# A change to a kernel

A Trainium2 kernel in raw Bass for eight cores. Each change is traced through the code before it is run; then its result is given, and at the end why.

## The inputs

From the reference program:

~~~python
kernel_name = 'mk_seq_preln_d1_jaxref_1024_db268a'
def setup_inputs(seed: int = 0):
    np.random.seed(seed)
    _w = jnp.asarray
    def _L0_attn_setup():
        import jax, jax.numpy as jnp
        import numpy as np
        NUM_HEADS = 1
        LN_EPS = 1e-05
        key = jax.random.key(seed)
        ks = jax.random.split(key, 4)
        B, L, D = (8, 4096, 1024)
        x = jax.random.normal(ks[0], (B, L, D), dtype=jnp.float32)
        qkv_w = jax.random.normal(ks[1], (3 * D, D), dtype=jnp.float32) * np.float32(np.sqrt(1.0 / D))
        qkv_b = jnp.zeros((3 * D,), dtype=jnp.float32)
        proj_w = jax.random.normal(ks[2], (D, D), dtype=jnp.float32) * np.float32(np.sqrt(1.0 / D))
        proj_b = jnp.zeros((D,), dtype=jnp.float32)
        return {'x': x, 'norm_w': jnp.ones((D,), dtype=jnp.float32), 'norm_b': jnp.zeros((D,), dtype=jnp.float32), 'qkv_w': qkv_w, 'qkv_b': qkv_b, 'proj_w': proj_w, 'proj_b': proj_b}
    _L0_attn_in = _L0_attn_setup()
    def _L0_ffn_setup():
        import jax, jax.numpy as jnp
        import numpy as np
        MANT_BITS = 8
        _PWL_X = jnp.linspace(-4.0, 4.0, 33, dtype=jnp.float32)
        _PWL_Y = 0.5 * _PWL_X * (1.0 + jax.lax.erf(_PWL_X / jnp.sqrt(jnp.float32(2.0))))
        def float2fix(x, mantissa_bits):
            s = jnp.float32(2.0 ** mantissa_bits)
            q = jnp.round(x * s) / s
            return x + jax.lax.stop_gradient(q - x)
        def pwlin_gelu_basic(x, mantissa_bits_in, mantissa_bits_out):
            xq = float2fix(x, mantissa_bits_in)
            y = jnp.interp(xq, _PWL_X, _PWL_Y)
            y = jnp.where(xq > 4.0, xq, jnp.where(xq < -4.0, jnp.float32(0.0), y))
            return float2fix(y, mantissa_bits_out)
        key = jax.random.key(seed)
        k_x, k_w1, k_b1, k_w2, k_b2 = jax.random.split(key, 5)
        dim, ff_dim = (1024, 4096)
        B, S = (32, 512)
        sc1 = 1.0 / np.sqrt(dim)
        sc2 = 1.0 / np.sqrt(ff_dim)
        return {'x': jax.random.normal(k_x, (B, S, dim), dtype=jnp.float32), 'w1': jax.random.uniform(k_w1, (dim, ff_dim), jnp.float32, -sc1, sc1), 'b1': jax.random.uniform(k_b1, (ff_dim,), jnp.float32, -sc1, sc1), 'w2': jax.random.uniform(k_w2, (ff_dim, dim), jnp.float32, -sc2, sc2), 'b2': jax.random.uniform(k_b2, (dim,), jnp.float32, -sc2, sc2)}
    _L0_ffn_in = _L0_ffn_setup()
    _d = {
        "L0_attn_x": _L0_attn_in["x"],
        "L0_attn_norm_w": _L0_attn_in["norm_w"],
        "L0_attn_norm_b": _L0_attn_in["norm_b"],
        "L0_attn_qkv_w": _L0_attn_in["qkv_w"],
        "L0_attn_qkv_b": _L0_attn_in["qkv_b"],
        "L0_attn_proj_w": _L0_attn_in["proj_w"],
        "L0_attn_proj_b": _L0_attn_in["proj_b"],
        "L0_ffn_w1": _L0_ffn_in["w1"],
        "L0_ffn_b1": _L0_ffn_in["b1"],
        "L0_ffn_w2": _L0_ffn_in["w2"],
        "L0_ffn_b2": _L0_ffn_in["b2"],
    }
    _x0 = _d["L0_attn_x"]
    _d["L0_attn_x"] = jax.random.normal(jax.random.fold_in(jax.random.key(seed), 1), (16, 2048, 1024), dtype=_x0.dtype)
    del _x0
    return _d
~~~

## The kernel

This version passes the check below. Parts that the changes do not touch are left out, as marked.

~~~python
import contextlib
import numpy as np
import ml_dtypes
import concourse.bass as bass
import concourse.mybir as mybir
from concourse.bass_utils import run_bass_kernel_spmd
F32 = mybir.dt.float32
BF16 = mybir.dt.bfloat16
I32 = mybir.dt.int32
AF = mybir.ActivationFunctionType
ALU = mybir.AluOpType
AX = mybir.AxisListType
T = 4096
TB = 2048
NB = 16
D = 1024
FF = 4096
NF = 32
LAG = 5
N_TOKENS = [[24], [25, 26], [27], [28, 29], [30], [31], [], [], []]
NX = 4
SCALE = float(np.float32(1.0) / np.float32(np.sqrt(np.float32(2048.0))))
EPS = 1e-5
BASE = 1152
CAP = 229344
OFF_Z = BASE
OFF_WQ = OFF_Z + 32768
OFF_WK = OFF_WQ + 16384
OFF_P = OFF_WK + 16384
OFF_GW = OFF_P + 16384
OFF_WV = OFF_GW + 16384
OFF_TM = OFF_WV + 16384
OFF_ZT = OFF_TM + 16384
OFF_N = OFF_ZT + 32768
OFF_EZ = OFF_N + 16384
OFF_RING = OFF_EZ + 4096
OFF_RB = OFF_RING + 6 * 4096
OFF_NW = OFF_RB + 4096
OFF_ROWS = OFF_NW + 4096
OFF_BVR = OFF_ROWS + 4096
OFF_SMALL = OFF_BVR + 2048
DTB = {F32: 4, BF16: 2, I32: 4}
LO = [0, 1, 2, 3]
HI = [4, 5, 6, 7]
XB = [LO, HI]
YB = [HI, LO]
G_GROUPS = [(0, 512, 1024, 0, 0), (1, 640, 1024, 1, 0), (7, 896, 1024, 1, 384), (2, 768, 1024, 2, 0),
            (6, 768, 1024, 2, 256), (3, 896, 1024, 3, 0), (5, 640, 1024, 3, 128), (3, 384, 896, 4, 0),
            (2, 256, 768, 5, 0), (4, 512, 1024, 6, 0), (1, 128, 640, 7, 0), (0, 0, 512, 8, 0)]
G_BANK = [[0, 1, 2, 3, 6, 5, 7, 4, 0], [2, 3, 1, 2, 3, 0, 1, 2, 3]]
G_ORDER = [0, 1, 2, 3, 4, 5, 6, 9, 7, 8, 10, 11]
G_SLOTS = [[0], [1, 2], [3, 4], [5, 6], [7], [8], [9], [10], [11]]
OUT0_SLOTS = {0: [0, 1], 1: [2], 2: [3], 3: [4], 4: [5], 6: [6], 7: [7], 8: [8]}
TR_PLACE = {7: (1, 0), 6: (2, 0), 5: (3, 0), 4: (0, 0), 3: (0, 512), 2: (3, 640), 1: (2, 768)}
RING_UNITS = ([("T", 0, k) for k in range(8)] + [("X", 1, t) for t in range(16)]
# ... lines 56 to 59 left out
UNIT = {unit: u for u, unit in enumerate(RING_UNITS)}
def h_bank(n):
    return 4 + (n % 4 if n < 32 else n % 2)
def build_program():
    nc = bass.Bass("TRN2", target_bir_lowering=False, dynamic_dma_scratch_size=1024)
    def din(name, shape, dtype=F32):
        return nc.dram_tensor(name, shape, dtype, kind="ExternalInput").ap()
    xs = din("xs", [T, D])
    xt_h = din("xt_h", [2, D, TB])
    wq_h = din("wq_h", [4, 128, 2048])
    wk_h = din("wk_h", [4, 128, 2048])
    wv_h = din("wv_h", [4, 128, 2048])
    p_h = din("p_h", [4, 128, 2048])
# ... lines 73 to 83 left out
    ys = nc.dram_tensor("ys", [T, D], F32, kind="ExternalOutput").ap()
    mscr = nc.dram_tensor("mscr", [2, TB], F32, kind="Internal").ap()
    z2scr = nc.dram_tensor("z2scr", [T, D], BF16, kind="Internal").ap()
    x1scr = nc.dram_tensor("x1scr", [T, D], F32, kind="Internal").ap()
    with contextlib.ExitStack() as stack:
        E = stack.enter_context
        def sb(name, shape, dtype, off):
            need = DTB[dtype]
            for s_ in shape[1:]:
                need *= s_
            assert off + need <= CAP, (name, off, need)
            return nc.alloc_sbuf_tensor_at(name, list(shape), dtype, offset=off)
        Z = sb("Z", [128, 16, 1024], BF16, OFF_Z)
        wq = sb("wq", [128, 8, 1024], BF16, OFF_WQ)
# ... lines 98 to 115 left out
        xin = [sb(f"xin{i}", [128, 1024], F32, xin_off[i]) for i in range(16)]
# ... lines 117 to 138 left out
        def small(name, shape, dtype=F32):
            need = DTB[dtype]
            for s_ in shape[1:]:
                need *= s_
            off = small_next[0]
            small_next[0] = off + (need + 31) // 32 * 32
            return sb(name, shape, dtype, off)
# ... lines 146 to 154 left out
        mv = small("mv", [128, 32, 2])
        sd = small("sd", [128, 32])
        sr = small("sr", [128, 32])
        nms = small("nms", [128, 32])
# ... lines 159 to 176 left out
        ceps2 = small("ceps2", [128, 1])
        c025 = small("c025", [128, 1])
        ones = small("ones", [128, 1])
        warm = small("warm", [128, 1])
        pf = E(nc.psum_tensor("pf", [128, 4096], F32))
        def bank(i, n=512, off=0):
            return pf[:, 512 * i + off:512 * i + off + n]
        def bank16(i):
            return pf[:, 512 * i:512 * (i + 1)].bitcast(BF16)
        names = ["d_const", "d_nwb", "d_nbb", "d_rows", "d_pb", "d_b2", "d_ms", "d_w2b", "d_half",
                 "pe_g", "pe_mt", "pe_tr", "pe_t1", "pe_sum", "pe_mv", "pe_s", "pe_m", "pe_n", "pe_rb", "pe_out",
                 "pe_h", "pe_y", "pe_o",
                 "v_set", "v_z", "v_mt", "v_bn", "v_st", "v_sr", "v_nms", "v_ap", "v_a12", "v_g", "v_t1", "v_sc", "v_col", "v_rows",
                 "v_max", "v_mb", "v_bv", "v_bvs", "v_bvr", "v_rc", "v_m", "v_n", "v_rb",
                 "v_x1", "v_bn2", "v_st2", "v_sr2", "v_bits", "v_ar", "v_d", "v_mul", "v_h", "v_u", "v_o",
                 "a_sd", "a_z", "a_sdx", "a_tr", "a_t1", "a_exp", "a_w", "a_m", "a_n", "a_tl", "a_sd2",
                 "a_z2", "a_k", "a_g", "a_i",
                 "g_acc", "g_ms", "g_nms2", "g_zt", "g_rb", "g_d", "g_b2"]
        S = {n: E(nc.semaphore(n)) for n in names}
        d_ring = [E(nc.semaphore(f"d_ring{i}")) for i in range(6)]
        d_x1st = [E(nc.semaphore(f"d_x1st{i}")) for i in range(4)]
        d_z2st = [E(nc.semaphore(f"d_z2st{i}")) for i in range(2)]
        d_z2cm = [E(nc.semaphore(f"d_z2cm{i}")) for i in range(2)]
        d_xh = [E(nc.semaphore(f"d_xh{i}")) for i in range(NX)]
        d_out = [E(nc.semaphore(f"d_out{i}")) for i in range(NX)]
        d_xin = [E(nc.semaphore(f"d_xin{i}")) for i in range(16)]
        d_mrow = [E(nc.semaphore(f"d_mrow{i}")) for i in range(4)]
        d_wq = [E(nc.semaphore(f"d_wq{i}")) for i in range(2)]
        d_wk = [E(nc.semaphore(f"d_wk{i}")) for i in range(2)]
        d_wv = [E(nc.semaphore(f"d_wv{i}")) for i in range(2)]
        d_p = [E(nc.semaphore(f"d_p{i}")) for i in range(2)]
        d_w1 = [E(nc.semaphore(f"d_w1{i}")) for i in range(8)]
        d_w2a = [E(nc.semaphore(f"d_w2a{i}")) for i in range(8)]
        def landed(eng, u):
            eng.wait_ge(d_ring[u % 6], 16 * (u // 6 + 1))
        def sync_program(s):
            def wait_slot(u):
                kind, b, i = RING_UNITS[u - 6]
                if kind == "T":
                    s.wait_ge(S["g_zt"], 16 * b + i + 1)
                elif kind == "X":
                    s.wait_ge(S["a_z"], 16 + i + 1)
                else:
                    s.wait_ge(S["a_tl"], 16 * b + i + 1)
            def load(u):
                if u >= 6:
                    wait_slot(u)
                kind, b, i = RING_UNITS[u]
                if kind == "T":
                    src = xt_h[b][128 * (i % 8):128 * (i % 8 + 1), 1024 * (i // 8):1024 * (i // 8 + 1)]
                else:
                    src = x_tile(16 * b + i)
                s.dma_start(out=ring[u % 6][:], in_=src).then_inc(d_ring[u % 6], 16)
            def store_means(b):
                s.wait_ge(S["v_mt"], b + 1)
                s.dma_start(out=mscr[b].rearrange("(t p) -> t p", p=128), in_=mt[:]).then_inc(S["d_ms"], 16)
            def load_mean_row(b, h):
                s.wait_ge(S["d_ms"], 16 * (b + 1))
                s.dma_start(out=mrow[2 * b + h][:],
                            in_=mscr[b, 1024 * h:1024 * (h + 1)].partition_broadcast(128)
                            ).then_inc(d_mrow[2 * b + h], 16)
            def load_bias_rows():
                s.dma_start(out=bqk[0:2, :], in_=bq2_h).then_inc(S["d_rows"], 16)
                s.dma_start(out=bqk[32:34, :], in_=bk2_h).then_inc(S["d_rows"], 16)
            def load_z2cm(c, js=range(8)):
                for j in js:
                    s.dma_start(out=z2cm[c % 2][:, j, :],
                                in_=z2scr[512 * c:512 * (c + 1), 128 * j:128 * (j + 1)],
                                transpose=True).then_inc(d_z2cm[c % 2], 16)
            def x_tile(g):
                return xs[128 * g:128 * (g + 1), :]
            s.dma_start(out=xin[0][:, 0:512], in_=xs[0:128, 0:512]).then_inc(d_xin[0], 16)
            s.dma_start(out=xin[0][:, 512:1024], in_=xs[0:128, 512:1024]).then_inc(S["d_half"], 16)
            for t in range(1, 16):
                s.dma_start(out=xin[t][:], in_=x_tile(t)).then_inc(d_xin[t], 16)
            s.dma_start(out=nwb[:], in_=nwb_h).then_inc(S["d_nwb"], 16)
            for dst, src in ((ident[:], ident_h), (cols[:], cols_h), (c2[:], c2_h)):
                s.dma_start(out=dst, in_=src).then_inc(S["d_const"], 16)
            s.wait_ge(d_wv[0], 32)
            s.dma_start(out=nbb[:], in_=nbb_h).then_inc(S["d_nbb"], 16)
            load_bias_rows()
            store_means(0)
            s.dma_start(out=rbb[:], in_=pbb_h).then_inc(S["d_pb"], 16)
            load_mean_row(0, 0)
            for u in range(UNIT["X", 1, 6]):
# ... lines 262 to 266 left out
            def store_z2(g):
                s.wait_ge(S["a_z2"], g + 1)
                s.dma_start(out=z2scr[128 * g:128 * (g + 1), :], in_=z2b[g % 2][:]).then_inc(d_z2st[g % 2], 16)
# ... lines 270 to 293 left out
            s.wait_ge(S["v_x1"], 16)
            s.dma_start(out=rbb[:], in_=pbb_h).then_inc(S["d_pb"], 16)
            for u in range(UNIT["T", 1, 6], UNIT["O", 1, 6]):
                load(u)
# ... lines 298 to 304 left out
            s.wait_ge(S["g_rb"], 32)
            s.dma_start(out=b2b[:], in_=b2b_h).then_inc(S["d_b2"], 16)
            s.wait_ge(S["a_tl"], 32)
            for i in range(4):
# ... lines 309 to 311 left out
            def half_tile(ap, c, k):
                r = 128 * (4 * c + k % 4)
                return ap[r:r + 128, 512 * (k // 4):512 * (k // 4 + 1)]
            def load_half(n):
                if n >= NX:
                    s.wait_ge(d_out[n % NX], 16 * (n // NX))
                s.dma_start(out=xh[n % NX][:], in_=half_tile(x1scr, n // 8, n % 8)).then_inc(d_xh[n % NX], 16)
# ... lines 319 to 332 left out
        def tensor_program(t):
            def g_mm(b, idx, tile, start, stop):
                row, c0, c1, gb_, off = G_GROUPS[idx]
                first = off == 0
                return t.matmul(bank(G_BANK[b][gb_], c1 - c0, off), Z[:, tile, 128 * row:128 * (row + 1)],
                                Z[:, tile, c0:c1], start=start, stop=stop, skip_group_check=not first)
            def transposes(b, j):
                if j == 7 or b == 1:
                    t.wait_ge(S["d_const"], 48)
                bk, off = TR_PLACE[j]
                out = bank16(bk)
                for i in range(j):
                    mm = t.transpose(out[:, off + 128 * i:off + 128 * (i + 1)], gm[:, i, 128 * j:128 * (j + 1)],
                                     ident[:])
                mm.then_inc(S["pe_tr"], 1)
            def col_sums(b, bk):
                t.wait_ge(S["g_acc"], 15 * (b + 1))
                for j in range(8):
                    mm = t.matmul(bank(bk, 1, j), acc[:, 128 * j:128 * (j + 1)], ones[:], start=True, stop=True)
                mm.then_inc(S["pe_sum"], 1)
            def mean_rows(b):
                t.wait_ge(S["g_ms"], 5 * (b + 1))
                for i in range(3):
                    mm = t.matmul(pf[0:16, 256:384], mpart[:, i, :], ident[:], start=(i == 0), stop=(i == 2),
                                  skip_group_check=True)
                mm.then_inc(S["pe_mt"], 1)
            def t1_tile(b, i):
                h, d = i // 8, 7 - i % 8 if b == 0 else i % 8
                if b == 0 and h == 0 and d < 7:
                    t.wait_ge(S["a_tr"], 7 - d)
                if i >= 4:
                    q = i - 4
                    t.wait_ge(S["v_t1"] if q % 2 else S["a_t1"], 8 * b + q // 2 + 1)
                for j in range(8):
                    if b == 0 and h == 0 and d == 7:
                        t.wait_ge(d_wq[j // 4], 32)
                    mm = t.matmul(bank(YB[b][3 - i % 4]), gm[:, j, 128 * d:128 * (d + 1)],
                                  wq[:, j, 512 * h:512 * (h + 1)], start=(j == 0), stop=(j == 7))
                mm.then_inc(S["pe_t1"], 1)
            def matvecs(b):
                t.wait_ge(S["v_col"], b + 1)
                o = 512 * XB[b][0]
                for j in range(8):
                    if b == 0 and j % 4 == 0:
                        t.wait_ge(d_wk[j // 4], 32)
                    for h in range(2):
                        t.matmul(pf[32 * h:32 * h + 2, o:o + 512], colq[:, j, :], wq[:, j, 512 * h:512 * (h + 1)],
# ... lines 380 to 401 left out
            def wait_m(b, i):
                t.wait_ge(S["v_m"] if i % 2 else S["a_m"], 8 * b + i // 2 + 1)
# ... lines 404 to 422 left out
            def wait_n_slot(b, s):
                if s in (8, 9):
                    t.wait_ge(S["v_rb"], 2 * b + s - 7)
                else:
                    j = s if s < 8 else s - 2
                    t.wait_ge(S["v_n"] if j % 2 else S["a_n"], 8 * b + j // 2 + 1)
            def n_stage(b):
# ... lines 430 to 432 left out
                for kt in range(8):
                    if b == 0 and kt % 4 == 0:
                        t.wait_ge(d_wv[kt // 4], 32)
                    wait_m(b, 2 * kt)
                    wait_m(b, 2 * kt + 1)
# ... lines 438 to 559 left out
            def w1_col(ft, j):
                o = 512 * (j % 2) + 128 * (ft % 4)
                return slice(o, o + 128)
            HALF1_BANKS = [6, 7]
            def y_tile(c, ft, tt):
                q, r = ft // 8, ft % 8
                return yt[:, r, q, tt, :] if c % 2 == 0 else yt[:, r, tt, q, :]
            def ffn1(c, ft):
                n = 32 * c + ft
                if n >= 34:
                    t.wait_ge(S["a_k"], n - 1)
                elif n >= 4:
                    t.wait_ge(S["a_k"], n - 3)
                if c == 0 and ft % 4 == 0:
                    t.wait_ge(d_w1[ft // 4], 32)
                for j in range(8):
                    mm = t.matmul(bank(h_bank(n)), w1[:, 4 * (ft // 4) + j // 2, w1_col(ft, j)],
                                  z2cm[c % 2][:, j, :], start=(j == 0), stop=(j == 7))
                mm.then_inc(S["pe_h"], 1)
# ... lines 579 to 590 left out
            def second_half(c, tt, r):
# ... lines 592 to 598 left out
                if c == 0 and tt == 0 and r == 0:
                    t.wait_ge(S["d_w2b"], 128)
                if tt == 0:
                    t.wait_ge(S["a_i"], 32 * c + 24 + r + 1)
# ... lines 603 to 639 left out
        def vector_program(v):
# ... lines 641 to 644 left out
            def stats(g):
                if g < 16:
                    v.wait_ge(d_xin[g], 16)
                    src = xin[g]
                else:
                    u = UNIT["X", 1, g - 16]
                    landed(v, u)
                    src = ring[u % 6]
                if g >= 2:
                    v.wait_ge(S["v_st"], g - 1)
                for h in range(2):
                    if g == 0 and h == 1:
                        v.wait_ge(S["d_half"], 16)
                    v.bn_stats(out=bn[g % 2][:, h, :], in_=src[:, 512 * h:512 * (h + 1)]
                               ).then_inc(S["v_bn"], 1)
                v.wait_ge(S["v_bn"], 2 * g + 2)
                v.bn_aggr(out=mv[:, g, :], in_=bn[g % 2][:]).then_inc(S["v_st"], 1)
            def finish_stats(g):
                v.wait_ge(S["a_sd"], g + 1)
                v.reciprocal(out=sr[:, g:g + 1], in_=sd[:, g:g + 1]).then_inc(S["v_sr"], 1)
                v.wait_ge(S["v_sr"], g + 1)
                v.tensor_scalar(out=nms[:, g:g + 1], in0=mv[:, g, 0:1], scalar1=sr[:, g:g + 1], scalar2=-1.0,
                                op0=ALU.mult, op1=ALU.mult).then_inc(S["v_nms"], 1)
            def mean_evict(b):
                v.wait_ge(S["pe_mt"], b + 1)
                if b == 1:
                    v.wait_ge(S["d_ms"], 16)
                v.tensor_copy(out=mt[:], in_=pf[0:16, 256:384]).then_inc(S["v_mt"], 1)
            def residual_scales(b):
                o = slice(16 * b, 16 * (b + 1))
                v.wait_ge(S["a_sdx"], b + 1)
                v.reciprocal(out=sx[:, o], in_=sdx[:, o]).then_inc(S["v_ap"], 1)
                v.wait_ge(S["v_ap"], b + 1)
                v.tensor_scalar(out=A1[:, o], in0=sx[:, o], scalar1=1.0, scalar2=None, op0=ALU.add)
                v.scalar_tensor_tensor(out=A2[:, o], in0=mv[:, o, 0], scalar=-1.0, in1=sx[:, o],
                                       op0=ALU.mult, op1=ALU.mult).then_inc(S["v_a12"], 1)
            def gram_evict(b, idx):
                row, c0, c1, gb_, off = G_GROUPS[idx]
                v.scalar_tensor_tensor(out=gm[:, row, c0:c1], in0=bank(G_BANK[b][gb_], c1 - c0, off),
                                       scalar=nwc[:, row:row + 1], in1=nwb[:, c0:c1],
                                       op0=ALU.mult, op1=ALU.mult).then_inc(S["v_g"], 1)
            def t1_evict(b, i):
                h, d = i // 8, 7 - i % 8 if b == 0 else i % 8
                if b == 1 and h == 0:
                    v.wait_ge(d_x1st[d // 2], 64)
                    v.wait_ge(S["a_z2"], 12 + d // 2 + 1)
                v.wait_ge(S["pe_t1"], 16 * b + i + 1)
                v.tensor_copy(out=t1m[:, d, 512 * h:512 * (h + 1)],
                              in_=bank(YB[b][3 - i % 4])).then_inc(S["v_t1"], 1)
            def columns(b, bk):
                v.wait_ge(S["pe_sum"], b + 1)
                if b == 0:
                    v.wait_ge(S["d_const"], 48)
                    for cc, k in ((colq, 1), (colk, 0)):
                        v.tensor_copy(out=cc[:, :, k], in_=nbc)
                else:
                    v.wait_ge(S["pe_mv"], 1)
                v.tensor_tensor(out=sc[:], in0=bank(bk, 8), in1=nwc, op=ALU.mult).then_inc(S["v_sc"], 1)
                v.wait_ge(S["v_sc"], b + 1)
                v.tensor_copy(out=colk[:, :, 1], in_=sc[:])
                v.scalar_tensor_tensor(out=colq[:, :, 0], in0=nbc, scalar=2048.0, in1=sc[:],
                                       op0=ALU.mult, op1=ALU.add).then_inc(S["v_col"], 1)
            def query_row(b, h, p):
                o = 512 * XB[b][0]
                v.scalar_tensor_tensor(out=rq[p:p + 2, 512 * h:512 * (h + 1)], in0=bqk[0:2, 512 * h:512 * (h + 1)],
                                       scalar=c2[:], in1=pf[32 * h:32 * h + 2, o:o + 512], op0=ALU.mult,
                                       op1=ALU.add).then_inc(S["v_rows"], 1)
            def key_row(b, h):
                o, p = 512 * XB[b][0], 64 + 32 * h
                v.tensor_tensor(out=rk[32 * h:32 * h + 2, 512 * h:512 * (h + 1)], in0=pf[p:p + 2, o:o + 512],
                                in1=bqk[32:34, 512 * h:512 * (h + 1)], op=ALU.add).then_inc(S["v_rows"], 1)
            def first_rows(b):
                v.wait_ge(S["d_rows"], 32 * (b + 1))
                if b == 1:
                    v.wait_ge(S["pe_s"], 8)
                    v.wait_ge(S["g_zt"], 16)
                v.wait_ge(S["pe_mv"], b + 1)
                query_row(b, 0, 0)
                query_row(b, 0, 32)
                key_row(b, 0)
                key_row(b, 1)
            def last_rows(b):
                query_row(b, 1, 0)
                query_row(b, 1, 32)
            def softmax_tile(b, qt, between):
                n = 8 * b + qt
                pair = YB[b][2 * (qt % 2)]
                v.wait_ge(S["pe_s"], n + 1)
                v.reduce_max(out=mx[:, n:n + 1], in_=pf[:, 512 * pair:512 * pair + 1024],
                             axis=AX.X).then_inc(S["v_max"], 1)
                v.wait_ge(S["v_max"], n + 1)
                v.tensor_scalar(out=mxb[:, n:n + 1], in0=mx[:, n:n + 1], scalar1=-SCALE, scalar2=None,
                                op0=ALU.mult).then_inc(S["v_mb"], 1)
                between()
                v.wait_ge(S["a_exp"], n + 1)
                v.reciprocal(out=rc[:, n:n + 1], in_=su[:, n:n + 1]).then_inc(S["v_rc"], 1)
            def bias_v(j):
                v.wait_ge(d_wv[j // 4], 32)
                if j == 0:
                    v.wait_ge(S["d_nbb"], 16)
                else:
                    v.wait_ge(S["v_bv"], j)
                v.scalar_tensor_tensor(out=junk[:], in0=wv[:, j, :], scalar=1.0, in1=nbb[:], op0=ALU.mult,
                                       op1=ALU.mult, accum_out=bvn[:, j:j + 1]).then_inc(S["v_bv"], 1)
            def bias_v_rows():
                v.wait_ge(S["v_bv"], 8)
                v.tensor_tensor(out=bvs[:], in0=bvn[:], in1=bvc, op=ALU.add).then_inc(S["v_bvs"], 1)
                v.wait_ge(S["v_bvs"], 1)
                for j in range(8):
                    v.tensor_scalar(out=bvr[:, j, :], in0=ident[:], scalar1=0.0, scalar2=bvs[:, j:j + 1],
                                    op0=ALU.mult, op1=ALU.add).then_inc(S["v_bvr"], 1)
            def m_evict(b, i):
                v.wait_ge(S["pe_m"], 16 * b + i + 1)
                v.tensor_copy(out=mm_[:, i // 2, 512 * (i % 2):512 * (i % 2 + 1)],
                              in_=bank((XB[b] + YB[b])[i % 8])).then_inc(S["v_m"], 1)
            def n_evict(b, i):
                s = i if i < 8 else i + 2
                v.wait_ge(S["pe_n"], 16 * b + i + 1)
                if i == 1:
                    v.wait_ge(S["g_zt"], 8 if b == 0 else 32)
                v.tensor_scalar(out=nn[:, i // 2, 512 * (i % 2):512 * (i % 2 + 1)],
                                in0=bank((XB[b] + YB[b])[s % 8]), scalar1=nwc[:, i // 2:i // 2 + 1],
                                scalar2=None, op0=ALU.mult).then_inc(S["v_n"], 1)
            def rb_evict(b):
                v.wait_ge(S["d_pb"], 16 * (b + 1))
                for h in range(2):
                    v.wait_ge(S["pe_rb"], 2 * b + h + 1)
                    v.tensor_tensor(out=rbb[:, 512 * h:512 * (h + 1)], in0=bank(XB[b][h]),
                                    in1=rbb[:, 512 * h:512 * (h + 1)], op=ALU.add).then_inc(S["v_rb"], 1)
            def x1_tile(b, m):
                g = 16 * b + m
                pair = YB[b][2 * (m % 2)]
                v.wait_ge(S["pe_out"], g + 1)
                v.wait_ge(S["g_rb"], g + 1)
                v.scalar_tensor_tensor(out=xo[g % 4][:], in0=pf[:, 512 * pair:512 * pair + 1024],
                                       scalar=sr[:, g:g + 1], in1=xo[g % 4][:], op0=ALU.mult,
                                       op1=ALU.add).then_inc(S["v_x1"], 1)
            def x1_scale(g):
                v.wait_ge(S["a_sd2"], g + 1)
                v.reciprocal(out=sr2[:, g:g + 1], in_=sd2[:, g:g + 1]).then_inc(S["v_sr2"], 1)
            def x1_stats(g):
                v.wait_ge(S["v_x1"], g + 1)
                if g >= 2:
                    v.wait_ge(S["v_st2"], g - 1)
                else:
                    v.wait_ge(S["v_st"], 32)
                for h in range(2):
                    v.bn_stats(out=bn[g % 2][:, h, :], in_=xo[g % 4][:, 512 * h:512 * (h + 1)]
                               ).then_inc(S["v_bn2"], 1)
                v.wait_ge(S["v_bn2"], 2 * g + 2)
                v.bn_aggr(out=mv2[:, g, :], in_=bn[g % 2][:]).then_inc(S["v_st2"], 1)
# ... lines 796 to 811 left out
            finish_stats(0)
            v.wait_ge(S["v_nms"], 1)
            v.tensor_scalar(out=Z[:, 0, 512:1024], in0=xin[0][:, 512:1024], scalar1=sr[:, 0:1], scalar2=nms[:, 0:1],
                            op0=ALU.mult, op1=ALU.add).then_inc(S["v_z"], 1)
            stats(1)
            finish_stats(1)
            for g in range(2, 17):
                if g < 16:
                    stats(g)
                if g >= 3:
                    finish_stats(g - 1)
            v.wait_ge(S["d_nwb"], 16)
            v.wait_ge(S["d_const"], 48)
            for k, idx in enumerate(G_ORDER):
                v.wait_ge(S["pe_g"], [1, 3, 3, 5, 5, 7, 7, 11, 11, 11, 11, 12][k])
                gram_evict(0, idx)
            for i in range(1, 12, 2):
                t1_evict(0, i)
                if i == 5:
                    bias_v(0)
                elif i == 7:
                    mean_evict(0)
                    bias_v(1)
                    bias_v(2)
                elif i == 9:
                    bias_v(3)
            columns(0, XB[0][3])
            bias_v(4)
            t1_evict(0, 13)
            bias_v(5)
            bias_v(6)
            residual_scales(0)
            t1_evict(0, 15)
            first_rows(0)
            for qt in range(8):
                softmax_tile(0, qt, lambda: last_rows(0) if qt == 0 else bias_v(7) if qt == 1 else None)
            bias_v_rows()
            for i in range(8):
                m_evict(0, 2 * i + 1)
                stats(16 + i)
                if i >= 1:
                    finish_stats(15 + i)
# ... lines 854 to 874 left out
            for i in range(9):
# ... lines 876 to 879 left out
                else:
                    n_evict(1, 2 * i - 1)
            v.tensor_scalar(out=b1x[:], in0=b1c, scalar1=256.0, scalar2=None, op0=ALU.mult).then_inc(S["v_set"], 1)
            out_stage(1)
            def low_bits(n):
                v.wait_ge(S["a_k"], n + 1)
                if n >= 5:
                    v.wait_ge(S["a_i"], n - 4)
                elif n == 4:
                    v.wait_ge(S["a_tl"], 32)
                elif n >= 2:
                    v.wait_ge(d_z2st[n - 2], 256)
                v.tensor_scalar(out=rbits[n % 5][:], in0=kb[n % 3][:], scalar1=63, scalar2=None,
                                op0=ALU.bitwise_and).then_inc(S["v_bits"], 1)
            def high_bits(n):
                v.wait_ge(S["v_bits"], n + 1)
                v.tensor_scalar(out=kb[n % 3][:], in0=kb[n % 3][:], scalar1=-64, scalar2=None,
                                op0=ALU.bitwise_and).then_inc(S["v_ar"], 1)
            def difference(n):
                v.wait_ge(S["a_g"], n + 1)
                v.tensor_tensor(out=gb[n % 3][:], in0=gb[n % 3][:], in1=ga[n % 3][:],
                                op=ALU.subtract).then_inc(S["v_d"], 1)
            def weigh(n):
                if n < 32:
                    v.wait_ge(S["v_d"], n + 1)
                else:
                    v.wait_ge(S["g_d"], n - 31)
                v.scalar_tensor_tensor(out=gb[n % 3][:], in0=rbits[n % 5][:], scalar=4.0, in1=gb[n % 3][:],
                                       op0=ALU.mult, op1=ALU.mult).then_inc(S["v_mul"], 1)
            def interpolate(n):
                v.wait_ge(S["v_mul"], n + 1)
                v.scalar_tensor_tensor(out=rbits[n % 5][:], in0=ga[n % 3][:], scalar=256.0, in1=gb[n % 3][:],
                                       op0=ALU.mult, op1=ALU.add).then_inc(S["v_h"], 1)
            def out_half(n):
                c, h, tt = n // 8, (n % 8) // 4, n % 4
# ... lines 915 to 929 left out
                v.scalar_tensor_tensor(out=xh[n % NX][:], in0=ub[:], scalar=float(2.0 ** -8),
                                       in1=xh[n % NX][:], op0=ALU.mult, op1=ALU.add).then_inc(S["v_o"], 1)
            out_steps = {4: 0, 5: 1, 7: 2, 8: 3, 10: 4, 16: 5, 24: 6}
            for n in range(259):
# ... lines 934 to 951 left out
            for n in range(56, 64):
                out_half(n)
        def scalar_program(a):
            a.wait_ge(S["v_set"], 1)
            a.activation(out=warm[:], in_=ceps[:], func=AF.Sqrt)
            def std(g):
                a.wait_ge(S["v_st"], g + 1)
                a.activation(out=sd[:, g:g + 1], in_=mv[:, g, 1:2], func=AF.Sqrt, bias=ceps2[:],
                             scale=float(1.0 + EPS)).then_inc(S["a_sd"], 1)
            def normalise(g):
                a.wait_ge(S["v_nms"], g + 1)
                if g < 16:
                    a.wait_ge(d_xin[g], 16)
                    src = xin[g]
                else:
                    u = UNIT["X", 1, g - 16]
                    landed(a, u)
                    src = ring[u % 6]
                if g == 16:
                    a.wait_ge(S["pe_g"], 12)
                    a.wait_ge(S["g_acc"], 15)
                cs = slice(0, 512 if g == 0 else 1024)
                a.activation(out=Z[:, g % 16, cs], in_=src[:, cs], func=AF.Identity, bias=nms[:, g:g + 1],
                             scale=sr[:, g:g + 1]).then_inc(S["a_z"], 1)
            def std_residual(b):
                o = slice(16 * b, 16 * (b + 1))
                a.wait_ge(S["v_st"], 16 * (b + 1))
                a.activation(out=sdx[:, o], in_=mv[:, o, 1], func=AF.Sqrt, bias=ceps[:],
                             scale=1.0).then_inc(S["a_sdx"], 1)
            def mirror(b, j):
                bk, off = TR_PLACE[j]
                a.wait_ge(S["pe_tr"], 7 * b + 8 - j)
                a.activation(out=gm[:, j, 0:128 * j], in_=bank16(bk)[:, off:off + 128 * j], func=AF.Copy,
                             scale=1.0).then_inc(S["a_tr"], 1)
            def t1_evict(b, i):
                h, d = i // 8, 7 - i % 8 if b == 0 else i % 8
                if b == 1 and h == 0:
                    a.wait_ge(d_x1st[d // 2], 64)
                    a.wait_ge(S["a_z2"], 12 + d // 2 + 1)
                a.wait_ge(S["pe_t1"], 16 * b + i + 1)
                a.activation(out=t1m[:, d, 512 * h:512 * (h + 1)], in_=bank(YB[b][3 - i % 4]), func=AF.Copy,
                             scale=1.0).then_inc(S["a_t1"], 1)
            def weights(b, qt):
                n = 8 * b + qt
                a.wait_ge(S["v_rc"], n + 1)
                a.activation(out=wsm[:, qt, :], in_=eb[n % 2][:], func=AF.Copy,
                             scale=rc[:, n:n + 1]).then_inc(S["a_w"], 1)
# ... lines 999 to 1016 left out
            def m_evict(b, i):
                a.wait_ge(S["pe_m"], 16 * b + i + 1)
                a.activation(out=mm_[:, i // 2, 512 * (i % 2):512 * (i % 2 + 1)],
                             in_=bank((XB[b] + YB[b])[i % 8]), func=AF.Copy, scale=1.0).then_inc(S["a_m"], 1)
            def n_evict(b, i):
                s = i if i < 8 else i + 2
                a.wait_ge(S["pe_n"], 16 * b + i + 1)
                if i == 0:
                    a.wait_ge(S["v_bv"], 8)
                    a.wait_ge(S["g_zt"], 8 if b == 0 else 32)
                    a.wait_ge(S["v_rows"], 6 * (b + 1))
                a.activation(out=nn[:, i // 2, 512 * (i % 2):512 * (i % 2 + 1)],
                             in_=bank((XB[b] + YB[b])[s % 8]), func=AF.Copy,
                             scale=nwc[:, i // 2:i // 2 + 1]).then_inc(S["a_n"], 1)
# ... lines 1031 to 1043 left out
            def std2(g):
                a.wait_ge(S["v_st2"], g + 1)
                a.activation(out=sd2[:, g:g + 1], in_=mv2[:, g, 1:2], func=AF.Sqrt, bias=ceps[:],
                             scale=1.0).then_inc(S["a_sd2"], 1)
            def normalise2(b, g):
                m = g - 16 * b
                a.wait_ge(S["g_nms2"], g + 1)
                if m == 0:
                    a.wait_ge(S["pe_sum"], 2)
                    a.wait_ge(S["a_w"], 8 * (b + 1))
                if m >= 2:
                    a.wait_ge(d_z2st[g % 2], 128 * b + 16 * (m // 2))
                a.activation(out=z2b[g % 2][:], in_=xo[g % 4][:], func=AF.Identity, bias=nms2[:, g:g + 1],
                             scale=sr2[:, g:g + 1]).then_inc(S["a_z2"], 1)
            def hidden(n):
                if n == 0:
                    a.wait_ge(S["v_set"], 2)
                a.wait_ge(S["pe_h"], n + 1)
                if n >= 3:
                    a.wait_ge(S["a_g"], n - 2)
                a.activation(out=kb[n % 3][:], in_=bank(h_bank(n)), func=AF.Identity,
                             bias=b1x[:, n % 32:n % 32 + 1], scale=256.0).then_inc(S["a_k"], 1)
            def gelus(n):
                a.wait_ge(S["v_ar"], n + 1)
                if n >= 3:
                    a.wait_ge(S["v_h"], n - 2)
                elif n == 2:
                    a.wait_ge(S["a_tl"], 32)
                a.activation(out=ga[n % 3][:], in_=kb[n % 3][:], func=AF.Gelu, scale=float(2.0 ** -8))
                a.activation(out=gb[n % 3][:], in_=kb[n % 3][:], func=AF.Gelu, bias=c025[:],
                             scale=float(2.0 ** -8)).then_inc(S["a_g"], 1)
            def activations(n):
                c, q, r = n // 32, n % 32 // 8, n % 8
                a.wait_ge(S["v_h"], n + 1)
                if c >= 1:
                    a.wait_ge(S["pe_y"], n - 31)
                a.activation(out=yt[:, r, q, :, :] if c % 2 == 0 else yt[:, r, :, q, :],
                             in_=rbits[n % 5][:].rearrange("p (a b) -> p a b", a=4), func=AF.Copy,
                             scale=1.0).then_inc(S["a_i"], 1)
# ... lines 1083 to 1097 left out
                        hidden(0)
                    std2(16 * b + m)
            std(0)
            normalise(0)
            std(1)
            normalise(1)
            for g in range(2, 17):
                if g < 16:
                    std(g)
                if g >= 3:
                    normalise(g - 1)
            std_residual(0)
            for j in range(7, 0, -1):
                mirror(0, j)
                if j % 2:
                    t1_evict(0, 7 - j)
            for i in range(8, 16, 2):
# ... lines 1115 to 1150 left out
        def gpsimd_program(g_):
            def accumulate(b, ks):
                if b == 1:
                    g_.wait_ge(S["a_w"], 8)
                else:
                    g_.wait_ge(S["v_z"], 1)
                for k in ks:
                    t0 = k + 1
                    g_.wait_ge(S["a_z"], 16 * b + t0 + 1)
                    if k >= 1:
                        g_.wait_ge(S["g_acc"], 15 * b + k)
                    g_.tensor_tensor(out=acc[:], in0=Z[:, 0, :] if k == 0 else acc[:], in1=Z[:, t0, :],
                                     op=ALU.add).then_inc(S["g_acc"], 1)
            def split_means(b):
                m = mv[:, 16 * b:16 * (b + 1), 0]
                g_.wait_ge(S["v_st"], 16 * (b + 1))
                if b == 1:
                    g_.wait_ge(S["pe_mt"], 1)
                g_.tensor_copy(out=mpart[:, 0, :], in_=m).then_inc(S["g_ms"], 1)
                g_.wait_ge(S["g_ms"], 5 * b + 1)
                g_.tensor_tensor(out=mrest[0][:], in0=m, in1=mpart[:, 0, :], op=ALU.subtract).then_inc(S["g_ms"], 1)
                g_.wait_ge(S["g_ms"], 5 * b + 2)
                g_.tensor_copy(out=mpart[:, 1, :], in_=mrest[0][:]).then_inc(S["g_ms"], 1)
                g_.wait_ge(S["g_ms"], 5 * b + 3)
                g_.tensor_tensor(out=mrest[1][:], in0=mrest[0][:], in1=mpart[:, 1, :],
                                 op=ALU.subtract).then_inc(S["g_ms"], 1)
                g_.wait_ge(S["g_ms"], 5 * b + 4)
                g_.tensor_copy(out=mpart[:, 2, :], in_=mrest[1][:]).then_inc(S["g_ms"], 1)
            def centre(b, k):
                u = UNIT["T", b, k]
                h, j = k // 8, k % 8
                if j == 0:
                    g_.wait_ge(d_mrow[2 * b + h], 16)
                    if b == 1:
                        g_.wait_ge(S["pe_out"], 8 * (h + 1))
                landed(g_, u)
                g_.tensor_tensor(out=zt[:, j, 1024 * h:1024 * (h + 1)], in0=ring[u % 6][:], in1=mrow[2 * b + h][:],
                                 op=ALU.subtract).then_inc(S["g_zt"], 1)
            def pair(w, i):
                return w[:, 2 * i:2 * i + 2, :].rearrange("p a b -> p (a b)")
            def load_wq(i):
                g_.dma_start(out=pair(wq, i), in_=wq_h[i]).then_inc(d_wq[i // 2], 16)
            def load_wk(i):
                g_.dma_start(out=pair(wk, i), in_=wk_h[i]).then_inc(d_wk[i // 2], 16)
            def load_wv(i):
                g_.dma_start(out=pair(wv, i), in_=wv_h[i]).then_inc(d_wv[i // 2], 16)
            def load_p(i):
                g_.dma_start(out=pair(pw, i), in_=p_h[i]).then_inc(d_p[i // 2], 16)
            def load_w1(i):
                g_.dma_start(out=pair(w1, i), in_=w1_h[i]).then_inc(d_w1[i // 2], 16)
            def load_w2a(k):
                g_.dma_start(out=w2[0][:, 4 * k:4 * k + 4, :].rearrange("p a b -> p (a b)"),
                             in_=w2_h[0, k]).then_inc(d_w2a[k], 16)
            def load_w2b(k):
                g_.dma_start(out=w2[1][:, 4 * k:4 * k + 4, :].rearrange("p a b -> p (a b)"),
                             in_=w2_h[1, k]).then_inc(S["d_w2b"], 16)
            def add_row(b, m):
                g = 16 * b + m
                g_.wait_ge(S["a_tl"], g + 1)
                g_.tensor_tensor(out=xo[g % 4][:], in0=xo[g % 4][:], in1=rbb[:], op=ALU.add).then_inc(S["g_rb"], 1)
            def scale_tile(g):
                g_.wait_ge(S["v_sr2"], g + 1)
                g_.tensor_scalar(out=nms2[:, g:g + 1], in0=mv2[:, g, 0:1], scalar1=sr2[:, g:g + 1],
                                 scalar2=-1.0, op0=ALU.mult, op1=ALU.mult).then_inc(S["g_nms2"], 1)
            accumulate(0, range(7))
            for i in range(4):
                load_wq(i)
            for k in range(7, 11):
                accumulate(0, [k])
                load_wv(k - 7)
            for k in range(11, 15):
                accumulate(0, [k])
                load_wk(k - 11)
            split_means(0)
            for i in range(4):
                load_p(i)
            for k in range(8):
                centre(0, k)
            accumulate(1, range(15))
# ... lines 1230 to 1267 left out
            for k in range(8):
                load_w2b(k)
            g_.wait_ge(S["d_b2"], 16)
            g_.tensor_scalar(out=b2b[:], in0=b2b[:], scalar1=256.0, scalar2=None,
                             op0=ALU.mult).then_inc(S["g_b2"], 1)
            for n in range(32, 256):
                g_.wait_ge(S["a_g"], n + 1)
# ... lines 1275 to 1283 left out
_CACHE = {}
def kernel(L0_attn_x, L0_attn_norm_w, L0_attn_norm_b, L0_attn_qkv_w, L0_attn_qkv_b,
           L0_attn_proj_w, L0_attn_proj_b, L0_ffn_w1, L0_ffn_b1, L0_ffn_w2, L0_ffn_b2):
    def f32(a):
        return np.ascontiguousarray(np.asarray(a, dtype=np.float32))
    x = f32(L0_attn_x)
    qkv_w, qkv_b = f32(L0_attn_qkv_w), f32(L0_attn_qkv_b)
# ... lines 1291 to 1293 left out
    def bcast(row):
        return np.ascontiguousarray(np.broadcast_to(row[None, :], (128, D)))
    def col(vec):
        return vec.reshape(-1, 128).T
    def pairs(slices):
        return f32(slices.reshape(-1, 2, 128, D).transpose(0, 2, 1, 3)).reshape(-1, 128, 2 * D)
    com = dict(
        wq_h=pairs(qkv_w[0:D].T), wk_h=pairs(qkv_w[D:2 * D].T), wv_h=pairs(qkv_w[2 * D:3 * D]), p_h=pairs(p.T),
        w1_h=pairs(w1.reshape(4, 2, 128, 8, 512).transpose(3, 0, 2, 1, 4)),
        w2_h=f32(w2.reshape(8, 4, 128, 2, 512).transpose(3, 0, 2, 1, 4)).reshape(2, 8, 128, 2048),
        nwb_h=bcast(nw), nbb_h=bcast(nb), pbb_h=bcast(pb), b2b_h=bcast(b2),
        bq2_h=f32(np.stack([qkv_b[0:D], qkv_b[0:D]])),
        bk2_h=f32(np.stack([qkv_b[D:2 * D], np.zeros(D, np.float32)])),
        c2_h=np.array([[2048.0], [1.0]], dtype=np.float32),
# ... lines 1308 to 1325 left out
~~~

## The check

Each version is built for the chip and then run in the instruction-level simulator with its race detector on. The run must end, and the outputs must be finite and agree with the reference within bounds. A version can fail by a data race, a semaphore race, a deadlock, NaN or inf, wrong values, a read of memory that it has not written, or a refusal by the build. The simulator fills memory that was never written with NaN and refuses most reads of bytes that still belong to an earlier tile. The race detector takes semaphore waits and drains, with what follows from them, as order. Queue order serves between TensorE's matmuls and transposes, except in the row-tile case below; on another engine it does not order a compute instruction's write after an earlier compute instruction's read, whatever the distance. It also counts as data races, when nothing orders them, two engines on one PSUM bank and 32-partition quadrant, reads included; two matmuls from different row tiles of one tiling mode into one bank and quadrant; and two Pool instructions in which different Q7 cores both read or both write the same 16 partitions, the cores being counted from each operand's start partition. A wait on an engine's compute instruction covers its earlier compute instructions. Most reads of SBUF or PSUM bytes last written under another tensor's name are refused, padding included.

## Change 1, to the kernel above

~~~diff
--- before.py
+++ after.py
@@ -19,6 +19,8 @@
 LAG = 5
 N_TOKENS = [[24], [25, 26], [27], [28, 29], [30], [31], [], [], []]
 NX = 4
+TOKEN_GROUPS = [[0], [1]] + [[g, g + 1] for g in range(2, 14, 2)] + [[g] for g in range(14, 32)]
+GROUP_OF = {g: k + 1 for k, tiles in enumerate(TOKEN_GROUPS) for g in tiles}
 SCALE = float(np.float32(1.0) / np.float32(np.sqrt(np.float32(2048.0))))
 EPS = 1e-5
 BASE = 1152
@@ -183,7 +185,7 @@
             return pf[:, 512 * i + off:512 * i + off + n]
         def bank16(i):
             return pf[:, 512 * i:512 * (i + 1)].bitcast(BF16)
-        names = ["d_const", "d_nwb", "d_nbb", "d_rows", "d_pb", "d_b2", "d_ms", "d_w2b", "d_half",
+        names = ["d_const", "d_nwb", "d_nbb", "d_rows", "d_pb", "d_b2", "d_ms", "d_w2b", "d_half", "d_half1",
                  "pe_g", "pe_mt", "pe_tr", "pe_t1", "pe_sum", "pe_mv", "pe_s", "pe_m", "pe_n", "pe_rb", "pe_out",
                  "pe_h", "pe_y", "pe_o",
                  "v_set", "v_z", "v_mt", "v_bn", "v_st", "v_sr", "v_nms", "v_ap", "v_a12", "v_g", "v_t1", "v_sc", "v_col", "v_rows",
@@ -201,7 +203,7 @@
         d_out = [E(nc.semaphore(f"d_out{i}")) for i in range(NX)]
         d_xin = [E(nc.semaphore(f"d_xin{i}")) for i in range(16)]
         d_mrow = [E(nc.semaphore(f"d_mrow{i}")) for i in range(4)]
-        d_wq = [E(nc.semaphore(f"d_wq{i}")) for i in range(2)]
+        d_wq = [E(nc.semaphore(f"d_wq{i}")) for i in range(4)]
         d_wk = [E(nc.semaphore(f"d_wk{i}")) for i in range(2)]
         d_wv = [E(nc.semaphore(f"d_wv{i}")) for i in range(2)]
         d_p = [E(nc.semaphore(f"d_p{i}")) for i in range(2)]
@@ -247,12 +249,14 @@
                 return xs[128 * g:128 * (g + 1), :]
             s.dma_start(out=xin[0][:, 0:512], in_=xs[0:128, 0:512]).then_inc(d_xin[0], 16)
             s.dma_start(out=xin[0][:, 512:1024], in_=xs[0:128, 512:1024]).then_inc(S["d_half"], 16)
-            for t in range(1, 16):
+            s.dma_start(out=xin[1][:, 0:512], in_=xs[128:256, 0:512]).then_inc(d_xin[1], 16)
+            s.dma_start(out=xin[1][:, 512:1024], in_=xs[128:256, 512:1024]).then_inc(S["d_half1"], 16)
+            for t in range(2, 16):
                 s.dma_start(out=xin[t][:], in_=x_tile(t)).then_inc(d_xin[t], 16)
             s.dma_start(out=nwb[:], in_=nwb_h).then_inc(S["d_nwb"], 16)
             for dst, src in ((ident[:], ident_h), (cols[:], cols_h), (c2[:], c2_h)):
                 s.dma_start(out=dst, in_=src).then_inc(S["d_const"], 16)
-            s.wait_ge(d_wv[0], 32)
+            s.wait_ge(d_wk[0], 32)
             s.dma_start(out=nbb[:], in_=nbb_h).then_inc(S["d_nbb"], 16)
             load_bias_rows()
             store_means(0)
@@ -364,8 +368,8 @@
                     q = i - 4
                     t.wait_ge(S["v_t1"] if q % 2 else S["a_t1"], 8 * b + q // 2 + 1)
                 for j in range(8):
-                    if b == 0 and h == 0 and d == 7:
-                        t.wait_ge(d_wq[j // 4], 32)
+                    if b == 0 and i % 8 == 0 and j % 4 == 0:
+                        t.wait_ge(d_wq[2 * h + j // 4], 16)
                     mm = t.matmul(bank(YB[b][3 - i % 4]), gm[:, j, 128 * d:128 * (d + 1)],
                                   wq[:, j, 512 * h:512 * (h + 1)], start=(j == 0), stop=(j == 7))
                 mm.then_inc(S["pe_t1"], 1)
@@ -653,18 +657,19 @@
                 if g >= 2:
                     v.wait_ge(S["v_st"], g - 1)
                 for h in range(2):
-                    if g == 0 and h == 1:
-                        v.wait_ge(S["d_half"], 16)
+                    if g <= 1 and h == 1:
+                        v.wait_ge(S["d_half1" if g else "d_half"], 16)
                     v.bn_stats(out=bn[g % 2][:, h, :], in_=src[:, 512 * h:512 * (h + 1)]
                                ).then_inc(S["v_bn"], 1)
                 v.wait_ge(S["v_bn"], 2 * g + 2)
                 v.bn_aggr(out=mv[:, g, :], in_=bn[g % 2][:]).then_inc(S["v_st"], 1)
             def finish_stats(g):
-                v.wait_ge(S["a_sd"], g + 1)
-                v.reciprocal(out=sr[:, g:g + 1], in_=sd[:, g:g + 1]).then_inc(S["v_sr"], 1)
-                v.wait_ge(S["v_sr"], g + 1)
-                v.tensor_scalar(out=nms[:, g:g + 1], in0=mv[:, g, 0:1], scalar1=sr[:, g:g + 1], scalar2=-1.0,
-                                op0=ALU.mult, op1=ALU.mult).then_inc(S["v_nms"], 1)
+                k, n = GROUP_OF[g], len(TOKEN_GROUPS[GROUP_OF[g] - 1])
+                v.wait_ge(S["a_sd"], k)
+                v.reciprocal(out=sr[:, g:g + n], in_=sd[:, g:g + n]).then_inc(S["v_sr"], 1)
+                v.wait_ge(S["v_sr"], k)
+                v.scalar_tensor_tensor(out=nms[:, g:g + n], in0=mv[:, g:g + n, 0], scalar=-1.0, in1=sr[:, g:g + n],
+                                       op0=ALU.mult, op1=ALU.mult).then_inc(S["v_nms"], 1)
             def mean_evict(b):
                 v.wait_ge(S["pe_mt"], b + 1)
                 if b == 1:
@@ -815,11 +820,14 @@
                             op0=ALU.mult, op1=ALU.add).then_inc(S["v_z"], 1)
             stats(1)
             finish_stats(1)
-            for g in range(2, 17):
-                if g < 16:
-                    stats(g)
-                if g >= 3:
-                    finish_stats(g - 1)
+            stats(2)
+            for g in range(3, 15, 2):
+                stats(g)
+                stats(g + 1)
+                finish_stats(g - 1)
+            stats(15)
+            finish_stats(14)
+            finish_stats(15)
             v.wait_ge(S["d_nwb"], 16)
             v.wait_ge(S["d_const"], 48)
             for k, idx in enumerate(G_ORDER):
@@ -827,24 +835,21 @@
                 gram_evict(0, idx)
             for i in range(1, 12, 2):
                 t1_evict(0, i)
-                if i == 5:
-                    bias_v(0)
-                elif i == 7:
+                if i == 7:
                     mean_evict(0)
-                    bias_v(1)
-                    bias_v(2)
-                elif i == 9:
-                    bias_v(3)
             columns(0, XB[0][3])
-            bias_v(4)
             t1_evict(0, 13)
-            bias_v(5)
-            bias_v(6)
             residual_scales(0)
             t1_evict(0, 15)
             first_rows(0)
+            def beside_scores(qt):
+                if qt == 0:
+                    last_rows(0)
+                else:
+                    bias_v(qt - 1)
             for qt in range(8):
-                softmax_tile(0, qt, lambda: last_rows(0) if qt == 0 else bias_v(7) if qt == 1 else None)
+                softmax_tile(0, qt, lambda: beside_scores(qt))
+            bias_v(7)
             bias_v_rows()
             for i in range(8):
                 m_evict(0, 2 * i + 1)
@@ -955,13 +960,16 @@
             a.wait_ge(S["v_set"], 1)
             a.activation(out=warm[:], in_=ceps[:], func=AF.Sqrt)
             def std(g):
-                a.wait_ge(S["v_st"], g + 1)
-                a.activation(out=sd[:, g:g + 1], in_=mv[:, g, 1:2], func=AF.Sqrt, bias=ceps2[:],
+                n = len(TOKEN_GROUPS[GROUP_OF[g] - 1])
+                a.wait_ge(S["v_st"], g + n)
+                a.activation(out=sd[:, g:g + n], in_=mv[:, g:g + n, 1], func=AF.Sqrt, bias=ceps2[:],
                              scale=float(1.0 + EPS)).then_inc(S["a_sd"], 1)
             def normalise(g):
-                a.wait_ge(S["v_nms"], g + 1)
+                a.wait_ge(S["v_nms"], GROUP_OF[g])
                 if g < 16:
                     a.wait_ge(d_xin[g], 16)
+                    if g == 1:
+                        a.wait_ge(S["d_half1"], 16)
                     src = xin[g]
                 else:
                     u = UNIT["X", 1, g - 16]
@@ -1101,11 +1109,14 @@
             normalise(0)
             std(1)
             normalise(1)
-            for g in range(2, 17):
-                if g < 16:
-                    std(g)
-                if g >= 3:
-                    normalise(g - 1)
+            for g in range(2, 14, 2):
+                std(g)
+                normalise(g)
+                normalise(g + 1)
+            std(14)
+            std(15)
+            normalise(14)
+            normalise(15)
             std_residual(0)
             for j in range(7, 0, -1):
                 mirror(0, j)
@@ -1189,7 +1200,9 @@
             def pair(w, i):
                 return w[:, 2 * i:2 * i + 2, :].rearrange("p a b -> p (a b)")
             def load_wq(i):
-                g_.dma_start(out=pair(wq, i), in_=wq_h[i]).then_inc(d_wq[i // 2], 16)
+                h, j = i // 2, 4 * (i % 2)
+                g_.dma_start(out=wq[:, j:j + 4, 512 * h:512 * (h + 1)],
+                             in_=wq_h[i].rearrange("p (a b) -> p a b", a=4)).then_inc(d_wq[i], 16)
             def load_wk(i):
                 g_.dma_start(out=pair(wk, i), in_=wk_h[i]).then_inc(d_wk[i // 2], 16)
             def load_wv(i):
@@ -1217,10 +1230,10 @@
                 load_wq(i)
             for k in range(7, 11):
                 accumulate(0, [k])
-                load_wv(k - 7)
+                load_wk(k - 7)
             for k in range(11, 15):
                 accumulate(0, [k])
-                load_wk(k - 11)
+                load_wv(k - 11)
             split_means(0)
             for i in range(4):
                 load_p(i)
@@ -1298,7 +1311,8 @@
     def pairs(slices):
         return f32(slices.reshape(-1, 2, 128, D).transpose(0, 2, 1, 3)).reshape(-1, 128, 2 * D)
     com = dict(
-        wq_h=pairs(qkv_w[0:D].T), wk_h=pairs(qkv_w[D:2 * D].T), wv_h=pairs(qkv_w[2 * D:3 * D]), p_h=pairs(p.T),
+        wq_h=f32(qkv_w[0:D].T.reshape(2, 4, 128, 2, 512).transpose(3, 0, 2, 1, 4)).reshape(4, 128, 2048),
+        wk_h=pairs(qkv_w[D:2 * D].T), wv_h=pairs(qkv_w[2 * D:3 * D]), p_h=pairs(p.T),
         w1_h=pairs(w1.reshape(4, 2, 128, 8, 512).transpose(3, 0, 2, 1, 4)),
         w2_h=f32(w2.reshape(8, 4, 128, 2, 512).transpose(3, 0, 2, 1, 4)).reshape(2, 8, 128, 2048),
         nwb_h=bcast(nw), nbb_h=bcast(nb), pbb_h=bcast(pb), b2b_h=bcast(b2),
~~~

### Trace

1. Hunks in order.
 - Module level: `TOKEN_GROUPS` and `GROUP_OF` are added.
 - Semaphores: `d_half1` is new, and `d_wq` grows from 2 to 4.
 - Sync: `xin[1]` is loaded in two halves, and the wait before `nbb` moves from `d_wv[0]` to `d_wk[0]`.
 - PE: `t1_tile` waits on `d_wq[2 * h + j // 4]` at 16.
 - Vector: `stats` waits `d_half1`; `finish_stats` works on groups; the opening loop is regrouped; `bias_v` moves into the softmax loop.
 - Scalar: `std` and `normalise` use groups, and their loop is regrouped.
 - Pool: `load_wq` writes `wq[:, j:j+4, 512h:512h+512]`, and the `wk` and `wv` loads swap places.
 - Host: the layout of `wq_h`.

2. Group numbers. The groups are [0], [1], [2,3], [4,5], ... [12,13], [14], ... [31]. `GROUP_OF` gives 0→1, 1→2, 2 and 3→3, 12 and 13→8, 14→9, 15→10, 16→11, 31→26. `a_sd`, `v_sr` and `v_nms` each rise by one per group, so the wait values must equal the group number when groups are taken in order. The printed second-half calls `finish_stats(15 + i)` for i=1.. take 16, 17, ..., numbers 11, 12, .... The scalar `std` calls for tiles 16 and up, and the call for tile 31, are in lines left out. One group per tile from 14 on keeps one increment per call there.

3. Does the vector/scalar handshake close on itself?
 - Vector: `stats(1)` gives `v_st`=2, then `finish_stats(1)` waits `a_sd`≥2. Scalar `std(1)` waits `v_st`≥1+1=2, which is met.
 - First trip, g=3: `stats(2)`, `stats(3)` and `stats(4)` give `v_st`=5, then `finish_stats(2)` waits `a_sd`≥3. Scalar `std(2)` needs `v_st`≥4, then `normalise(2)` and `normalise(3)` need `v_nms`≥3.
 - Middle trip, g=7: `v_st`=9, `finish_stats(6)` needs `a_sd`≥5, and `std(6)` needs `v_st`≥8.
 - Last trip, g=13: `v_st`=15, `finish_stats(12)` needs 8, and `std(12)` needs 14.
 - Tail: `stats(15)` gives 16; `std(14)` needs 15 and `std(15)` needs 16. `finish_stats(14)` waits 9 and `finish_stats(15)` waits 10, while `normalise(14)` waits `v_nms`≥9.

 In this handshake Vector waits on no normalise's own count, and each `v_nms` count that a normalise waits for comes from a `finish_stats` ahead of Vector's next wait on `a_sd`, so there is no cycle. `bn[g % 2]` keeps its `v_st`≥g-1 wait.

4. Operands and values in the grouped forms. `sd[:, g:g + n]` and `mv[:, g:g + n, 1]` are both [128, n]; `std_residual` already feeds such a strided slice to the same engine. The new `nms` is (mean × -1) × `sr`, against mean × `sr` × -1 before: the same value. `sr` is read after `v.wait_ge(S["v_sr"], k)`, the count of this group's reciprocal; on Vector a read after a write needs a wait or an explicit drain, since the Trainium skill's VectorE page says the DRAIN that follows every op does not make a read-after-write safe. Scalar's read of `sr` follows `v_nms` for the group, which covers the earlier reciprocal. All inputs start at partition 0.

5. `xin[1]` in halves. Who reads the second half? `stats(1)` waits `d_xin[1]` through `v.wait_ge(d_xin[g], 16)`, then `S["d_half1" if g else "d_half"]` before h=1. `normalise(1)` reads all 1024 columns and waits `d_xin[1]` and then `d_half1`. `normalise(0)` still reads 512 columns, and the other half of tile 0 is normalised on Vector after its own `d_half` wait. Each semaphore receives a single 16, so an intermediate count cannot be mistaken for completion.

6. `wq`, host against device. The reshape (2,4,128,2,512) indexes (j half, jj, p, h, c). Transposed by (3,0,2,1,4) it becomes (h, j half, p, jj, c), folded to 4 blocks with i = 2h + j half. Pool takes `h, j = i // 2, 4 * (i % 2)`: block 1 goes to h=0, j=4..7, and block 2 to h=1, j=0..3. The source `"p (a b) -> p a b"` with a=4 gives b=512, matching the destination [128,4,512]. Row 128·j+p is the same row that `pairs` used. The f32-to-bf16 cast is issued from Pool, where casts belong. Runs are 1024 bytes in SBUF and the partition is dim 0. A DMA now has about 512 short runs instead of 128. Does that exhaust `dynamic_dma_scratch_size=1024`? Read as 1024 bytes in each of 16 partitions per ring, it holds 1024 descriptors of 16 bytes; how the builder counts it is not printed, so a small doubt stays.

7. `wq` readers. For b=0, i=0 (h=0), `t1_tile` waits `d_wq[0]` at j=0 and `d_wq[1]` at j=4; the reads are h=0 of j 0..3 and 4..7, exactly blocks 0 and 1. At i=8 (h=1) it waits `d_wq[2]` and `d_wq[3]`. For i=1..7 the earlier waits on the same PE queue stand. `matvecs` reads both halves: it waits `v_col`, and `columns(0, ...)` comes after `t1_evict(0, 11)`, which waits `pe_t1`≥12, so PE has already passed the i=8 waits. Each `d_wq` ends at 16, so no wait of 32 remains in printed code.

8. The swap of `wk` and `wv`. `load_wk(0)` now follows `accumulate(0, [7])`, that is `a_z`≥9, instead of `a_z`≥13; `load_wv` moves later. Do `xin` tiles lie under `wk`? `xin_off` is in lines left out. Printed facts: the 16 tiles need 65536 bytes, and OFF_TM to the end of OFF_N is 16384+32768+16384 = 65536, none of it filled by weights in this phase. That fits but does not prove the placement. If tiles 9 to 12 lay under `wk`, a race would follow; nothing printed places them there.

9. `nbb` and the sync wait. Formerly `d_wv[0]`≥32 followed the second `wv` load, issued after accumulate k=8 with `a_z`≥10. Now `d_wk[0]`≥32 follows `load_wk(1)`, also after k=8 with `a_z`≥10. Whatever `nbb` or the bias rows overlay, the same tiles are ordered as before. `load_wk(0)` and `load_wk(1)` supply exactly 32, and neither depends on sync's later loads.

10. `bias_v` moved. At qt=1 `bias_v(0)` waits `d_wv[0]`≥32 and `d_nbb`≥16; at qt=5 `bias_v(4)` waits `d_wv[1]`≥32; `bias_v(7)` runs after qt=7. Pool issues the `wv` loads before `split_means(0)`, with no softmax result needed, so no loop of waits forms. `junk` and `bvn` are serialised by `v.wait_ge(S["v_bv"], j)`. `last_rows(0)` stays at qt=0.

11. Could something overwrite `nbb` or `junk` now that they live longer? The scalar `n_evict` waits `v_bv`≥8 before its first write to `nn`, which fits an overlay there. Vector's first `m_evict` comes after `bias_v_rows`, which waits `v_bv`≥8. Scalar's `m_evict(0, 0)` and `weights` can run before `bias_v(7)`, so an overlay with `mm_` or `wsm` would matter; their offsets are left out. In the passing code `bias_v(7)` at qt=1 had no printed wait against `weights(0, 0)`, which argues `wsm` is separate, and the same probe is not available for `mm_`. `bias_v_rows` writes `bvr` afterwards with its own increments, as before.

12. Weighing. The counters, host layout, halves and DMA counts all agree by hand. Two placements stay unseen: `xin` against `wk`, and `nbb`/`junk` against `mm_`. A fault there would be a data race, ahead of a builder refusal over descriptors. The riskiest new access with a printed closure is PE's read of the second column half of `wq`, closed by `t.wait_ge(d_wq[2 * h + j // 4], 16)` at i=8. The forecast is that the version passes.

Verdict before the run: it passes the check (chance of passing: 80 in 100).

### Result

The version passed the check. It also gave the right result on a Trainium2 chip.

## Why change 1 passed

A near version failed with a semaphore race:

~~~text
SemaphoreRace: DVE (I-8013) waits for semaphore $108 d_half >= 16, which can be met by SP (I-163) (incremented it to 16) and also by SP (I-165) (incremented it to 32): on hardware the wait may pass after either.
~~~

From that version to this one:

~~~diff
--- before.py
+++ after.py
@@ -186,5 +186,5 @@
         def bank16(i):
             return pf[:, 512 * i:512 * (i + 1)].bitcast(BF16)
-        names = ["d_const", "d_nwb", "d_nbb", "d_rows", "d_pb", "d_b2", "d_ms", "d_w2b", "d_half",
+        names = ["d_const", "d_nwb", "d_nbb", "d_rows", "d_pb", "d_b2", "d_ms", "d_w2b", "d_half", "d_half1",
                  "pe_g", "pe_mt", "pe_tr", "pe_t1", "pe_sum", "pe_mv", "pe_s", "pe_m", "pe_n", "pe_rb", "pe_out",
                  "pe_h", "pe_y", "pe_o",
@@ -251,5 +251,5 @@
             s.dma_start(out=xin[0][:, 512:1024], in_=xs[0:128, 512:1024]).then_inc(S["d_half"], 16)
             s.dma_start(out=xin[1][:, 0:512], in_=xs[128:256, 0:512]).then_inc(d_xin[1], 16)
-            s.dma_start(out=xin[1][:, 512:1024], in_=xs[128:256, 512:1024]).then_inc(S["d_half"], 16)
+            s.dma_start(out=xin[1][:, 512:1024], in_=xs[128:256, 512:1024]).then_inc(S["d_half1"], 16)
             for t in range(2, 16):
                 s.dma_start(out=xin[t][:], in_=x_tile(t)).then_inc(d_xin[t], 16)
@@ -257,5 +257,5 @@
             for dst, src in ((ident[:], ident_h), (cols[:], cols_h), (c2[:], c2_h)):
                 s.dma_start(out=dst, in_=src).then_inc(S["d_const"], 16)
-            s.wait_ge(d_wv[0], 32)
+            s.wait_ge(d_wk[0], 32)
             s.dma_start(out=nbb[:], in_=nbb_h).then_inc(S["d_nbb"], 16)
             load_bias_rows()
@@ -659,5 +659,5 @@
                 for h in range(2):
                     if g <= 1 and h == 1:
-                        v.wait_ge(S["d_half"], 16 * (g + 1))
+                        v.wait_ge(S["d_half1" if g else "d_half"], 16)
                     v.bn_stats(out=bn[g % 2][:, h, :], in_=src[:, 512 * h:512 * (h + 1)]
                                ).then_inc(S["v_bn"], 1)
@@ -970,5 +970,5 @@
                     a.wait_ge(d_xin[g], 16)
                     if g == 1:
-                        a.wait_ge(S["d_half"], 32)
+                        a.wait_ge(S["d_half1"], 16)
                     src = xin[g]
                 else:
~~~

The split of tile 1 is where the near version broke. Its second half arrives by its own DMA, and two readers need it: `stats(1)` on the vector engine and `normalise(1)` on the scalar engine. This version gives that DMA a semaphore of its own, `.then_inc(S["d_half1"], 16)`. The readers wait `S["d_half1" if g else "d_half"]` and `a.wait_ge(S["d_half1"], 16)`, so each 16 can come from one DMA only.

In the near version both second halves incremented `d_half`. The message names the vector wait `d_half >= 16`, which SP I-163 (to 16) and I-165 (to 32) can both meet. By the diff, where the first is a context line and the second differs, these are the loads of `xin[0][:, 512:1024]` and `xin[1][:, 512:1024]`. The rule comes from the message; the DMA page supports it, since two DMAs in flight on one semaphore can fill the count between them before the first has landed.

Much of the rest closes in print: for tiles 0 to 15 the group numbers match the counts of `a_sd` and `v_nms`, the `wq` host blocks match the loads, and `matvecs` is covered for `wq` through `v_col`. The same diff moves the `nbb` wait from `d_wv[0]` to `d_wk[0]`, which no message concerns.

The trace in hindsight. Step 5 decided it: each half semaphore receives a single 16, exactly what the near version lacked. The counts in steps 2, 3 and 7 recount correctly: `v_st` 5 against `std(2)`'s 4, 9 against 8, 15 against 14.

Step 9 says "the same tiles are ordered as before": both waits do follow `a_z`≥10, so this stands.

Step 6 guessed how the builder counts scratch; the pass settles that the build accepts the loads. Steps 8 and 11 rested on left-out offsets for `xin` and for `nbb`/`junk` against `mm_`; the pass shows that the detector found no race there. Step 2 left the scalar calls for tiles 16 and up unseen, and the run ended.

To carry over. When one more DMA is split into halves, check that each wait on a half's semaphore counts every increment of it that is ordered neither after that wait nor after the increments it counts, and that every reader of the whole tile waits for both halves.
